# A change to a kernel

A Trainium2 kernel in raw Bass. Each change is traced through the code before it is run; then its result is given, and at the end why.

## The reference

~~~python
import numpy as np
import jax
import jax.numpy as jnp
def _softmax(x, axis=-1):
    return jax.nn.softmax(x, axis=axis)
def _gelu(x):
    return jax.nn.gelu(x, approximate=True)
def _silu(x):
    return jax.nn.silu(x)
def _sigmoid(x):
    return jax.nn.sigmoid(x)
def _layernorm(x, axis=-1, eps=1e-5):
    m = jnp.mean(x, axis=axis, keepdims=True)
    v = jnp.var(x, axis=axis, keepdims=True)
    return (x - m) / jnp.sqrt(v + eps)
def _scatter_add(tgt, idx, src, axis=0):
    return tgt.at[idx].add(src)
def _segment_sum(src, seg, n):
    return jax.ops.segment_sum(src, seg, n)
kernel_name = 'mk_adj_preln_d1_adj_256_5315cd'
def setup_inputs(seed: int = 0):
    np.random.seed(seed)
    _w = jnp.asarray
    def _rec_inputs():
        import jax
        import jax.numpy as jnp
        _gk = jax.random.key(seed)
        x = -0.0005207 + 1.001 * jax.random.normal(jax.random.fold_in(_gk, 1), (8192, 256), jnp.float32)
        _a = jax.random.bernoulli(jax.random.fold_in(_gk, 2), 0.00390625, (8192, 8192))
        adj = _a.astype(jnp.int32)
        return x, adj
    x, adj = _rec_inputs()
    def _L0_gnn_setup():
        import jax, jax.numpy as jnp
        import numpy as np
        N, F_IN, F_OUT = (8192, 256, 256)
        ALPHA = 0.2
        NEG = -9000000000000000.0
        key = jax.random.key(seed)
        k1, k2, k3, k4, k5 = jax.random.split(key, 5)
        h = jax.random.normal(k1, (N, F_IN), dtype=jnp.float32)
        adj = jax.random.randint(k2, (N, N), 0, 2, dtype=jnp.int32)
        W_w = jax.random.normal(k3, (F_IN, F_OUT), dtype=jnp.float32) / np.sqrt(F_IN)
        W_b = jax.random.normal(k4, (F_OUT,), dtype=jnp.float32) * 0.01
        a = jax.random.normal(k5, (2 * F_OUT, 1), dtype=jnp.float32) / np.sqrt(2 * F_OUT)
        return {'h': h, 'adj': adj, 'W_w': W_w, 'W_b': W_b, 'a': a}
    _L0_gnn_all = _L0_gnn_setup()
    _L0_gnn_in = {k: v for k, v in _L0_gnn_all.items() if k in ('W_w', 'W_b', 'a', )}
    del _L0_gnn_all
    return {
        "x": x,
        "adj": adj,
        "L0_gnn_W_w": _L0_gnn_in["W_w"],
        "L0_gnn_W_b": _L0_gnn_in["W_b"],
        "L0_gnn_a": _L0_gnn_in["a"],
    }
def reference(x, adj, L0_gnn_W_w, L0_gnn_W_b, L0_gnn_a):
    import jax
    import jax.numpy as jnp
    def _L0_gnn_ref(h, adj, W_w, W_b, a):
        import jax, jax.numpy as jnp
        import numpy as np
        N, F_IN, F_OUT = (8192, 256, 256)
        ALPHA = 0.2
        NEG = -9000000000000000.0
        Wh = h @ W_w + W_b
        a1 = a[:F_OUT, 0]
        a2 = a[F_OUT:, 0]
        e = jax.nn.leaky_relu((Wh @ a1)[:, None] + (Wh @ a2)[None, :], negative_slope=ALPHA)
        attention = jnp.where(adj > 0, e, NEG)
        attention = jax.nn.softmax(attention, axis=1)
        h_prime = attention @ Wh
        return h_prime
    h = jnp.maximum(_layernorm(x, axis=-1), 0.0)
    x = x + _L0_gnn_ref(h, adj, L0_gnn_W_w, L0_gnn_W_b, L0_gnn_a)
    return x
_drawn_inputs = setup_inputs
def setup_inputs(seed=0):
    import zlib
    import numpy as np
    out = dict(_drawn_inputs(seed))
    spreads = {}
    factors = {'L0_gnn_W_b': 6.633}
    for name, (base, spread) in spreads.items():
        noise = np.random.default_rng([zlib.crc32(name.encode()), seed]).standard_normal(out[name].shape)
        drawn = base * np.exp(spread * noise) if base else spread * noise
        out[name] = jnp.asarray(drawn.astype(out[name].dtype))
    for name, factor in factors.items():
        out[name] = (out[name] * factor).astype(out[name].dtype)
    return out
~~~

## The kernel

This version passes the check below. Parts that the changes do not touch are left out, as marked.

~~~python
import concourse.bass as bass
from concourse import mybir
from contextlib import ExitStack
from math import log
F32 = mybir.dt.float32
F16 = mybir.dt.float16
BF16 = mybir.dt.bfloat16
I32 = mybir.dt.int32
U8 = mybir.dt.uint8
ALU = mybir.AluOpType
ACT = mybir.ActivationFunctionType
AX = mybir.AxisListType
P = 128
QP = 32
NQ = P // QP
SLOPE = 0.2
GAIN = (1.0 - SLOPE) / SLOPE
EPS = 1e-5
EXPONENT = 0x7F800000
HEADROOM = 2.0 ** 11
TOP_WEIGHT = 2.0 ** -2
SCALE = 2.0 ** 14
TINY = 2.0 ** -100
RSQRT_SEED = float(0x5F3759DF)
ROOT_ABOVE = float(0x1FC00000)
def gat_layer(nc, x, adj, W_w, W_b, a, out):
    N, F = x.shape
    F1 = F + 1
    F2 = F + 2
    NB = N // P
    R = 1024
    NS = N // R
    M = R // P
    H = M // 2
    NC = 4
    Y = NB // NC
    CW = Y // 4
    NI = Y // 2
    NK = NB // 2
    SETS = 8
    SQ = R // QP // SETS
    NSET = NC * SETS
    R8 = 12
    RING = 4
    KF = F // P
    PAIRS = NB // 2
    WH = 6
    GROUPS = [(0, 0, 1, 0), (0, 1, 2, 4)] + [(b // Y, b % Y // 4, b % Y // 4 + 2, b) for b in range(8, NB, 8)]
    STATS_AT = [None, None, (0, 2), (2, 2)] + [(4 * g - 12, 4) for g in range(4, 9)]
    STEPS = 12
    XG = Y
    x_cols = x.rearrange("(a k w c e) f -> a k c w (e f)", a=NQ, k=NC, w=CW, c=QP)
    x_rows = x.rearrange("(s h m p) f -> s h p m f", h=2, m=H, p=P)
    out_rows = out.rearrange("(s h m p) f -> s h p m f", h=2, m=H, p=P)
    adj_v = adj.rearrange("(s n q r) (a k j) -> s n k a r q j", n=SETS, q=SQ, r=QP, a=NQ, k=NC)
    q_dram = nc.dram_tensor("q_rows", [NS, R], F32)
    q_store = q_dram.ap().rearrange("s r -> (s r)").rearrange("(a z c e) -> a c z e", a=NQ, z=NC * CW, c=QP)
    ctx = ExitStack()
    with ctx:
        def sb(name, shape, dt):
            return ctx.enter_context(nc.sbuf_tensor(name, shape, dt))
        def sem(name):
            return ctx.enter_context(nc.semaphore(name))
        X = sb("X", [P, NB, F2], F32)
        X16 = X[:, :, :].bitcast(F16).rearrange("p b (k f) -> p b k f", k=2)
        rows8 = sb("adj_rows8", [P, R8, SQ, 4 * QP * CW], U8)
        cols8 = sb("adj_cols8", [P, 2, CW, R, 4], U8)
        xr = sb("xr", [P, 2, H, F], F32)
        none = sb("rows_without_edge", [P, M], F32)
        part_mean = sb("part_mean", [P, F], F32)
        r_j = sb("r_j", [P, NB], F32)
        r_2 = r_j[:, :].rearrange("p (k e) -> p k e", e=2)
        c_j = sb("c_j", [P, NB], F32)
        sigma = sb("sigma", [P, NB // 2], F32)
        rden = sb("rden", [P, M], F32)
        EB = 2 * RING
        work = sb("work", [P, 2 * RING * R + EB * R + R], F32)
        Wt = work[:, 0:2 * RING * R].rearrange("p (u e i) -> p u e i", u=RING, e=2)
        Et = work[:, 2 * RING * R:(2 * RING + EB) * R].bitcast(F16).rearrange("p (b k i) -> p b k i", b=EB, k=2)
        q_odd = sb("q_odd", [P, R], F32)
        q_bc = [work[:, (2 * RING + EB) * R:], q_odd[:, :]]
        x_in = work[:, 0:NB * F].rearrange("p (b f) -> p b f", b=NB)
        scratch = xr[:, :, :, :].rearrange("p k m f -> p (k m f)")
        hT = cols8[:, 1].rearrange("p w i e -> p (w i e)").bitcast(F32)[:, 0:4 * F].rearrange("p (k c n) -> p k c n", k=2, c=KF)
        hs = scratch[:, 0:KF * PAIRS].rearrange("p (c n) -> p c n", c=KF)
        ones = scratch[:, 512:640]
        a_row = scratch[:, 640:1152].rearrange("p (n f) -> p n f", n=2)
        hb = scratch[:, 640:896]
        prod = scratch[:, 1152:1408]
        st = scratch[:, 1408:1504].rearrange("p (n v) -> p n v", n=XG)
        mv = scratch[:, 1504:1536].rearrange("p (n v) -> p n v", n=XG)
# ... lines 92 to 95 left out
        s_t = scratch[:, 1824:1952].rearrange("p (b n) -> p b n", n=2)
# ... lines 97 to 99 left out
        mean = sb("mean_hw", [P, F], F32)
        Wx = q_odd[:, 0:KF * F2].rearrange("p (k f) -> p k f", k=KF)
        bias = q_odd[:, KF * F2:(KF + 1) * F2]
        ident = q_odd[:, (KF + 1) * F2:(KF + 1) * F2 + P]
        t_j = sb("t_j", [P, NB], F32)
        z_j = sb("z_j", [P, NB], F32)
        q_j = sb("q_j", [P, NB], F32)
# ... lines 107 to 109 left out
        GROUP = [max(g for g in range(len(GROUPS)) if GROUPS[g][3] <= b) for b in range(NB)]
        acc = ctx.enter_context(nc.psum_tensor("acc", [P, M, 512], F32))
        ps_hT = [acc[:, 0, :], acc[:, 1, :]]
        ps_wh = acc[:, 2:2 + WH, :]
        ps_sum = acc[:, 7, 0:1]
        ps_top = acc[:, 0, :]
        ps_mean = acc[:, 1, :]
        s_par = sem("params_loaded")
        s_bias = sem("bias_loaded")
        s_x = [sem(f"x_loaded{k}") for k in range(len(GROUPS))]
        s_rows = [sem(f"adj_loaded{k}") for k in range(R8)]
        s_q0 = sem("first_q_stored")
        s_qst = sem("q_stored")
        s_q = sem("q_loaded")
        s_xr = [sem(f"x_rows_loaded{k}") for k in range(2)]
        s_xb = [sem(f"x_rows_and_bias{k}") for k in range(2)]
        s_out = [sem(f"out_stored{k}") for k in range(2)]
# ... lines 127 to 141 left out
        s_whp = sem("wh_in_psum")
        s_st = sem("s_t_read")
# ... lines 144 to 148 left out
        s_X = sem("X_ready")
# ... lines 150 to 152 left out
        s_dg = sem("extremes_on_diagonal")
        s_top = sem("extremes_of_all_ready")
        s_zt = sem("exponents_ready")
        s_exp = sem("exps_ready")
        s_qn = sem("q_ready")
        s_rf = sem("r_and_sigma_ready")
        s_hb = sem("mean_h_ready")
        s_tot = sem("mean_wh_in_psum")
        s_mean = sem("mean_wh_ready")
        s_T = sem("adj_transposed")
        s_W = sem("products_ready")
        s_M = sem("weights_ready")
        s_H = sem("weights_hi_ready")
        s_E = sem("weights_split")
        s_pe = sem("units_multiplied")
        s_fin = sem("acc_complete")
        s_rden = sem("rden_ready")
        s_ev = sem("acc_read")
        s_pm = sem("mean_part_ready")
        s_mn = sem("means_added")
        NPE = NK - 3
        block = ctx.enter_context(nc.Block())
        @block.sync
        def _(sp):
            def load_x(g):
                k, lo, hi, b = GROUPS[g]
                xk = x_in[:, k * Y:(k + 1) * Y, :].rearrange("p (w e) f -> p w (e f)", e=4)
                for q in range(NQ):
                    sp.dma_start(xk[QP * q:QP * (q + 1), lo:hi], x_cols[q, k][:, lo:hi]).then_inc(s_x[g], 16)
            load_x(0)
            for k in range(KF):
                sp.dma_start(Wx[:, k, 0:F], W_w[k * P:(k + 1) * P, :]).then_inc(s_par, 16)
            for k in range(2):
                sp.dma_start(a_row[:, k, :], a[k * F:(k + 1) * F, :].rearrange("f o -> o f").broadcast_to([P, F])).then_inc(s_par, 16)
            for g in range(1, len(GROUPS)):
                load_x(g)
            sp.dma_start(bias[:, 0:F], W_b.rearrange("(o f) -> o f", o=1).broadcast_to([P, F])).then_inc(s_bias, 16)
            def load_q(s):
                sp.dma_start(q_bc[s % 2], q_dram.ap()[s:s + 1, :].broadcast_to([P, R])).then_inc(s_q, 16)
            def load_xr(s, half):
                sp.dma_start(xr[:, half], x_rows[s, half]).then_inc(s_xr[half], 16)
            def store(s, half):
                sp.dma_start(out_rows[s, half], xr[:, half]).then_inc(s_out[half], 16)
            def store_q(q, lo, hi, done):
                sp.dma_start(q_store[q][:, lo:hi], q_j[QP * q:QP * (q + 1), 4 * lo:4 * hi].rearrange("p (z e) -> p z e", e=4)).then_inc(done, 16)
            NZ = NC * CW
            sp.wait_ge(s_qn, 1)
            store_q(0, 0, NZ // 2, s_q0)
            sp.wait_ge(s_q0, 16)
            load_q(0)
            store_q(0, NZ // 2, NZ, s_qst)
            for q in range(1, NQ):
                store_q(q, 0, NZ, s_qst)
            sp.wait_ge(s_qst, 16 * NQ)
            sp.wait_ge(s_X, NB)
            sp.wait_ge(s_mean, 1)
            for s in range(NS):
                if s + 1 < NS:
                    sp.wait_ge(s_W, NK * s + 1)
                    load_q(s + 1)
                if s:
                    for half in range(2):
                        sp.wait_ge(s_mn, M * s - H * (1 - half))
                        store(s - 1, half)
                for half in range(2):
                    if s:
                        sp.wait_ge(s_out[half], 16 * s)
                    load_xr(s, half)
            for half in range(2):
                sp.wait_ge(s_mn, M * NS - H * (1 - half))
                store(NS - 1, half)
            for half in range(2):
                sp.wait_ge(s_out[half], 16 * NS)
        @block.gpsimd
        def _(pool):
            nc.gpsimd.memset(ident, 0.0).then_inc(s_ident, 1)
            pool.wait_ge(s_ident, 1)
            nc.gpsimd.affine_select(out=ident, in_=ident, compare_op=ALU.not_equal, fill=1.0, base=0,
                                    pattern=[[-1, P]], channel_multiplier=1).then_inc(s_ident, 1)
            def normalise(b):
                pool.wait_ge(s_norm, GROUP[b] + 1)
                nc.gpsimd.tensor_scalar(x_in[:, b, :], x_in[:, b, :], rstd[:, b:b + 1], shift[:, b:b + 1],
                                        ALU.mult, ALU.add).then_inc(s_hp, 1)
            def load_quadrant(n, q):
                s, k, m = n // NSET, n % NSET // SETS, n % SETS
                pool.dma_start(rows8[QP * q:QP * (q + 1), n % R8], adj_v[s, m, k, q]).then_inc(s_rows[n % R8], 16)
            def load_adj(n):
                if n >= R8:
                    pool.wait_ge(s_T, n - R8 + 1)
                for q in range(NQ):
                    load_quadrant(n, q)
            def add_mean(s):
                pool.wait_ge(s_mean, 1)
                for m in range(M):
                    pool.wait_ge(s_ev, M * s + m + 1)
                    if M * s + m:
                        pool.wait_ge(s_mn, M * s + m)
                    nc.gpsimd.tensor_scalar(part_mean[:, :], mean[:, :], none[:, m:m + 1], None, ALU.mult).then_inc(s_pm, 1)
                    pool.wait_ge(s_pm, M * s + m + 1)
                    nc.gpsimd.tensor_tensor(xr[:, m // H, m % H, :], xr[:, m // H, m % H, :], part_mean[:, :], ALU.add).then_inc(s_mn, 1)
            def add_bias(s, half):
                pool.wait_ge(s_xr[half], 16 * s + 16)
                pool.dma_start(xr[:, half], W_b.rearrange("(o m f) -> o m f", o=1, m=1).broadcast_to([P, H, F]),
                               accum_op=ALU.add).then_inc(s_xb[half], 16)
            for b in range(4, NB):
                normalise(b)
                turn, at = divmod(b - 4, 3)
                if at < 2 and 2 * turn + at < NQ * SETS:
                    load_quadrant(*divmod(2 * turn + at, NQ))
            pool.wait_ge(s_q, 16)
            for n in range(SETS, NSET * NS):
                load_adj(n)
                if n >= NSET and n % NSET == R8 + 9:
                    add_mean(n // NSET - 1)
                if n % NSET == 2 * R8 + 3:
                    for half in range(2):
                        add_bias(n // NSET, half)
        @block.scalar
        def _(act):
            act.wait_ge(s_ones, 1)
            nc.scalar.activation(sc[:, 20:21], ones[:, 0:1], ACT.Exp)
            act.wait_ge(s_par, 16 * (KF + 2))
            nc.scalar.activation(prod, Wx[:, 0, 0:F], ACT.Square, accum_out=sc[:, 0:1])
            nc.scalar.activation(X[:, NB - 3, 0:F], Wx[:, 1, 0:F], ACT.Square, accum_out=sc[:, 1:2]).then_inc(s_wsq, 1)
            def normalise(b):
                act.wait_ge(s_norm, GROUP[b] + 1)
                nc.scalar.activation(x_in[:, b, :], x_in[:, b, :], ACT.Relu, scale=rstd[:, b:b + 1],
                                     bias=shift[:, b:b + 1]).then_inc(s_h, 1)
            def copy_hT(p):
                act.wait_ge(s_ht, 2 * p + 2)
                if p >= 2:
                    act.wait_ge(s_whp, 2 * p - 2)
                for c in range(KF):
                    nc.scalar.activation(hT[:, p % 2, c, :], ps_hT[p % 2][:, 2 * c * P:2 * c * P + 2 * P], ACT.Relu,
                                         accum_out=hs[:, c, p:p + 1]).then_inc(s_hT, 1)
            def column_exps(p):
                act.wait_ge(s_tt, p + 1)
                nc.scalar.activation(c_j[:, 2 * p:2 * p + 2], s_t[:, 2 * p:2 * p + 2, 1], ACT.Exp, scale=-1.0,
                                     bias=t_top[:, p:p + 1]).then_inc(s_cexp, 1)
            def x_high(b):
                act.wait_ge(s_cexp, b // 2 + 1)
                nc.scalar.mul(X16[:, b, 0, 0:F], ps_wh[:, b % WH, 0:F], c_j[:, b:b + 1]).then_inc(s_xhi, 1)
            for b in range(4):
                normalise(b)
            copy_hT(0)
            for p in range(PAIRS + 1):
                if p >= 2:
                    x_high(2 * p - 4)
                    x_high(2 * p - 3)
                if p >= 1:
                    column_exps(p - 1)
                if p + 1 < PAIRS:
                    copy_hT(p + 1)
            def product(g, i):
                s, k = g // NC, NI * (g % NC) + i
                if k == 0:
                    act.wait_ge(s_q, 16 * s + 16)
                before = NK * s + k - RING
                if before >= 0:
                    act.wait_ge(s_E, before + 1)
                for e in range(2):
                    ins = nc.scalar.mul(Wt[:, i % RING, e, :], q_bc[s % 2], r_j[:, 2 * k + e:2 * k + e + 1])
                ins.then_inc(s_W, 1)
            def high(g, i):
                s, k = g // NC, NI * (g % NC) + i
                act.wait_ge(s_M, NK * s + k + 1)
                before = NK * s + k - RING
                if before >= 0:
                    row, u = before // NK, before % NK
                    if u >= NK - 2:
                        act.wait_ge(s_fin, M * row + M)
                    else:
                        act.wait_ge(s_pe, NPE * row + max(u, 1))
                at = 2 * (i % RING)
                nc.scalar.mul(Et[:, at:at + 2, 0, :], Wt[:, i % RING], SCALE).then_inc(s_H, 1)
            act.wait_ge(s_zt, 1)
            nc.scalar.activation(q_j[:, :], z_j[:, :], ACT.Exp, scale=-GAIN)
            nc.scalar.activation(sc[:, 9:10], sc[:, 5:6], ACT.Exp, scale=GAIN).then_inc(s_exp, 1)
            act.wait_ge(s_zt, 2)
            nc.scalar.activation(r_j[:, :], t_j[:, :], ACT.Exp, scale=-GAIN)
            nc.scalar.activation(t_fac, t_top, ACT.Exp, scale=-1.0, bias=sc[:, 13:14]).then_inc(s_exp, 1)
            x_high(NB - 2)
            x_high(NB - 1)
            act.wait_ge(s_rf, 1)
            def between_rows(g):
                product(g, 5)
                high(g, 2)
            product(0, 0)
            product(0, 1)
            high(0, 0)
            product(0, 2)
            high(0, 1)
            product(0, 3)
            product(0, 4)
            for g in range(NC * NS):
                for i in range(NI):
                    later, at = divmod(NI * g + i + RING, NI)
                    if g == 0 and i == 0:
# ... lines 351 to 364 left out
        def _(dve):
            steps = [0]
            def step(ins):
                steps[0] += 1
                ins.then_inc(s_chain, 1)
                dve.wait_ge(s_chain, steps[0])
            nc.vector.memset(ones, 1.0).then_inc(s_ones, 1)
            def stats(g, lo, hi):
                b = GROUPS[g][3]
                dve.wait_ge(s_x[g], 16 * NQ)
                for n in range(lo, hi):
                    nc.vector.bn_stats(st[:, b % XG + n, :], x_in[:, b + n, :]).then_inc(s_bn, 1)
            def of_group(g):
                k, lo, hi, b = GROUPS[g]
                return b, 4 * (hi - lo)
            def variances(g, lo, hi):
                b, n = of_group(g)
                dve.wait_ge(s_bn, b + hi)
                for i in range(lo, hi):
                    ins = nc.vector.bn_aggr(mv[:, b % XG + i, :], st[:, b % XG + i, :])
                ins.then_inc(s_var, hi - lo)
            def root_step(g, k):
                b, n = of_group(g)
                a, v, y = newt[:, 0:n], var[:, 0:n], rstd[:, b:b + n]
                mean_x, var_x = mv[:, b % XG:b % XG + n, 0], mv[:, b % XG:b % XG + n, 1]
                if k == 0:
                    dve.wait_ge(s_var, b + n)
                    ins = nc.vector.tensor_scalar(v, var_x, EPS, None, ALU.add)
                else:
                    dve.wait_ge(s_root, (STEPS - 1) * g + k)
                    if k == 1:
                        ins = nc.vector.tensor_scalar(y.bitcast(I32), v.bitcast(I32), -0.5, RSQRT_SEED, ALU.mult, ALU.add)
                    elif k == STEPS - 1:
                        nc.vector.scalar_tensor_tensor(out=shift[:, b:b + n], in0=mean_x, scalar=-1.0, in1=y,
                                                       op0=ALU.mult, op1=ALU.mult).then_inc(s_norm, 1)
                        dve.wait_ge(s_norm, g + 1)
                        return
                    elif k % 3 == 2:
                        ins = nc.vector.scalar_tensor_tensor(out=a, in0=y, scalar=-0.5, in1=y, op0=ALU.mult, op1=ALU.mult)
                    elif k % 3 == 0:
                        ins = nc.vector.tensor_tensor(a, a, v, ALU.mult)
                    else:
                        ins = nc.vector.scalar_tensor_tensor(out=y, in0=a, scalar=1.5, in1=y, op0=ALU.add, op1=ALU.mult)
                ins.then_inc(s_root, 1)
            def read_s_t(p):
                dve.wait_ge(s_whp, 2 * p + 2)
                at = 2 * p % WH
                nc.vector.tensor_copy(s_t[:, 2 * p:2 * p + 2, :], ps_wh[:, at:at + 2, F:F2]).then_inc(s_st, 1)
            def greater_t(p):
                dve.wait_ge(s_st, p + 1)
                nc.vector.tensor_scalar(t_top[:, p:p + 1], s_t[:, 2 * p, 1:2], s_t[:, 2 * p + 1, 1:2], sc[:, 12:13],
                                        ALU.min, ALU.add).then_inc(s_tt, 1)
            def x_low(b):
                dve.wait_ge(s_xhi, b + 1)
                nc.vector.scalar_tensor_tensor(out=X16[:, b, 1, 0:F], in0=ps_wh[:, b % WH, 0:F], scalar=c_j[:, b:b + 1],
                                               in1=X16[:, b, 0, 0:F], op0=ALU.mult, op1=ALU.subtract).then_inc(s_X, 1)
            def inverse_power(o, v, top_value):
                step(nc.vector.tensor_scalar(o.bitcast(I32), v.bitcast(I32), EXPONENT, EXPONENT, ALU.bitwise_and, ALU.bitwise_xor))
                step(nc.vector.tensor_scalar(o, o, top_value, None, ALU.mult))
            def norms_at_once(g):
                b, n = of_group(g)
                variances(g, 0, n)
                for k in range(STEPS):
                    root_step(g, k)
# ... lines 429 to 444 left out
            def bounds():
                dve.wait_ge(s_sq, 1)
                nc.vector.tensor_copy(sc[:, 2:3], ps_sum).then_inc(s_sqr, 1)
                dve.wait_ge(s_sqr, 1)
                step(nc.vector.tensor_scalar(sc[:, 3:4].bitcast(I32), sc[:, 2:3].bitcast(I32), 0.5, ROOT_ABOVE, ALU.mult, ALU.add))
                step(nc.vector.tensor_scalar(sc[:, 3:4], sc[:, 3:4], float(F) ** 0.5, 1.0, ALU.mult, ALU.max))
                inverse_power(sc[:, 8:9], sc[:, 3:4], 2.0 * HEADROOM)
                nc.vector.tensor_scalar(sc[:, 12:13], sc[:, 8:9].bitcast(I32), log(2.0) * 2.0 ** -23, -127.0 * log(2.0), ALU.mult, ALU.add).then_inc(s_lnx, 1)
                dve.wait_ge(s_lnx, 1)
            def norms(p, turn):
                for g in range(2, len(GROUPS)):
                    at, turns = STATS_AT[g]
                    each = 8 // turns
                    n = p - at
                    if turn == 0 and 1 <= n < turns + (g > 2):
                        variances(g, each * n - each, each * n)
                    if turn == 1 and 0 <= n < turns:
                        stats(g, each * n, each * n + each // 2)
                    if turn == 2 and 0 <= n < turns:
                        stats(g, each * n + each // 2, each * n + each)
                    if g == 2 and turn == 4 and n == turns - 1:
                        variances(g, each * n, each * n + each)
                        for k in range(STEPS):
                            root_step(g, k)
                    step_now = 5 * (n - turns) + turn
                    if g > 2 and 0 <= step_now < STEPS:
                        root_step(g, step_now)
            def pair(p):
                norms(p, 0)
                if p >= 1:
                    read_s_t(p - 1)
                norms(p, 1)
                if p >= 1:
                    greater_t(p - 1)
                norms(p, 2)
                if p >= 2:
                    x_low(2 * p - 4)
                norms(p, 3)
                if p >= 2:
                    x_low(2 * p - 3)
                norms(p, 4)
            def bias_s_t():
                dve.wait_ge(s_bias, 16)
                for n in range(2):
                    ins = nc.vector.tensor_tensor_reduce(out=X[:, NB - 1 - n, 0:F], in0=bias[:, 0:F], in1=a_row[:, n, :],
                                                         scale=-SLOPE, scalar=0.0, op0=ALU.mult, op1=ALU.add,
                                                         accum_out=bias[:, F + n:F + n + 1])
                step(ins)
                step(nc.vector.tensor_tensor(sc[:, 24:25], bias[:, F:F + 1], bias[:, F + 1:F + 2], ALU.add))
            def transpose(g, m):
                n = SETS * g + m
                dve.wait_ge(s_rows[n % R8], 16 * NQ * (n // R8 + 1))
                if g > 1:
                    dve.wait_ge(s_M, NI * (g - 1))
                rows = cols8[:, g % 2, :, m * SQ * QP:(m + 1) * SQ * QP, :].rearrange("p w i e -> p w (i e)").bitcast(I32)
                nc.vector.transpose(rows.rearrange("p w (q r) -> p q w r", q=SQ),
                                    rows8[:, n % R8].bitcast(I32).rearrange("p q (w c) -> p q w c", w=CW)).then_inc(s_T, 1)
            first_groups()
            for p in range(PAIRS):
                pair(p)
                if p == 0:
                    bounds()
                if p == PAIRS - SETS - 1:
                    bias_s_t()
                if p >= PAIRS - SETS:
                    transpose(0, p - PAIRS + SETS)
            read_s_t(PAIRS - 1)
            dve.wait_ge(s_st, PAIRS)
            t_in = s_t[:, :, 1]
            nc.vector.tensor_reduce(ext[:, 0:1], t_in, AX.X, ALU.max)
            step(nc.vector.tensor_reduce(sc[:, 4:5], t_in, AX.X, ALU.min))
            nc.vector.tensor_scalar(ext[:, 1:2], sc[:, 4:5], -1.0, None, ALU.mult).then_inc(s_ext, 1)
            greater_t(PAIRS - 1)
            x_low(NB - 4)
            dve.wait_ge(s_extT, 1)
            step(nc.vector.tensor_reduce(sc[0:2, 21:22], ps_top[0:2, 0:P], AX.X, ALU.max))
            nc.vector.tensor_scalar(sc[0:2, 22:24], ident[0:2, 0:2], sc[0:2, 21:22], None, ALU.mult).then_inc(s_dg, 1)
            x_low(NB - 3)
            dve.wait_ge(s_top, 1)
# ... lines 524 to 526 left out
            step(nc.vector.tensor_scalar(z_j[:, :], s_t[:, :, 0], sc[:, 24:25], sc[:, 10:11], ALU.add, ALU.max))
            nc.vector.tensor_scalar(z_j[:, :], z_j[:, :], top[:, 1:2], top[:, 0:1], ALU.min, ALU.add).then_inc(s_zt, 1)
            nc.vector.tensor_scalar(sc[:, 13:14], sc[:, 12:13], top[:, 1:2], None, ALU.subtract)
            nc.vector.tensor_scalar(t_j[:, :], t_in, top[:, 0:1], None, ALU.subtract).then_inc(s_zt, 1)
            dve.wait_ge(s_exp, 1)
            inverse_power(sc[:, 14:15], sc[:, 9:10], TOP_WEIGHT)
            nc.vector.tensor_scalar(q_j[:, :], q_j[:, :], sc[:, 14:15], None, ALU.mult).then_inc(s_qn, 1)
            dve.wait_ge(s_exp, 2)
            nc.vector.tensor_scalar(sigma[:, :], t_fac, sc[:, 14:15], None, ALU.mult)
            for e in range(2):
                ins = nc.vector.tensor_tensor(r_2[:, :, e], r_2[:, :, e], t_fac, ALU.mult)
            ins.then_inc(s_rf, 1)
            dve.wait_ge(s_rf, 1)
            x_low(NB - 2)
            x_low(NB - 1)
            dve.wait_ge(s_hT, KF * PAIRS)
            step(nc.vector.tensor_reduce(h_sum[:, :], hs, AX.X, ALU.add))
            for c in range(KF):
                ins = nc.vector.tensor_scalar(hb[:, c * P:(c + 1) * P], ones, h_sum[:, c:c + 1], 1.0 / N, ALU.mult, ALU.mult)
            ins.then_inc(s_hb, 1)
            dve.wait_ge(s_cexp, PAIRS)
            step(nc.vector.tensor_copy(X16[:, :, 0, F], c_j[:, :]))
            nc.vector.tensor_tensor(X16[:, :, 1, F], c_j[:, :], X16[:, :, 0, F], ALU.subtract).then_inc(s_den, 1)
            dve.wait_ge(s_tot, 1)
            nc.vector.tensor_copy(mean[:, :], ps_mean[:, 0:F]).then_inc(s_mean, 1)
            def weights(g, i):
                k = NI * (g % NC) + i
                dve.wait_ge(s_W, NI * g + i + 1)
                dve.wait_ge(s_T, SETS * (g + 1))
                edges = cols8[:, g % 2, i // 2, :, 2 * (i % 2):2 * (i % 2) + 2].rearrange("p i e -> p e i")
                slot = Wt[:, i % RING]
                nc.vector.scalar_tensor_tensor(out=slot, in0=slot, scalar=sigma[:, k:k + 1], in1=edges,
                                               op0=ALU.max, op1=ALU.min).then_inc(s_M, 1)
            def low(g, i):
                dve.wait_ge(s_H, NI * g + i + 1)
                at = 2 * (i % RING)
                nc.vector.scalar_tensor_tensor(out=Et[:, at:at + 2, 1, :], in0=Wt[:, i % RING], scalar=SCALE,
                                               in1=Et[:, at:at + 2, 0, :], op0=ALU.mult, op1=ALU.subtract).then_inc(s_E, 1)
            def finish(s, half):
                lo = H * half
                dve.wait_ge(s_fin, M * s + (lo + H))
                dve.wait_ge(s_xb[half], 16 * s + 16)
                step(nc.vector.tensor_scalar(rden[:, lo:lo + H], acc[:, lo:lo + H, F], TINY, None, ALU.max))
                if s:
                    dve.wait_ge(s_mn, M * s + (lo + H - M))
                nc.vector.tensor_scalar(none[:, lo:lo + H], rden[:, lo:lo + H], TINY, None, ALU.is_equal)
                nc.vector.reciprocal(rden[:, lo:lo + H], rden[:, lo:lo + H]).then_inc(s_rden, 1)
                dve.wait_ge(s_rden, 2 * s + (half + 1))
                for m in range(lo, lo + H):
                    nc.vector.scalar_tensor_tensor(out=xr[:, half, m - lo, :], in0=acc[:, m, 0:F], scalar=rden[:, m:m + 1],
                                                   in1=xr[:, half, m - lo, :], op0=ALU.mult, op1=ALU.add).then_inc(s_ev, 1)
            def turn(g, m):
                if g + 1 < NC * NS:
                    transpose(g + 1, m)
            def chunk(g):
                for i in range(NI - 1):
                    weights(g, i + 1)
                    low(g, i)
                    turn(g, i)
                turn(g, NI - 1)
                if g + 1 < NC * NS:
                    weights(g + 1, 0)
                low(g, NI - 1)
            def chunk_after_last(g):
                weights(g, 1)
                low(g, 0)
                turn(g, 0)
                weights(g, 2)
                low(g, 1)
                weights(g, 3)
                turn(g, 1)
                finish(g // NC - 1, 0)
                weights(g, 4)
                finish(g // NC - 1, 1)
                weights(g, 5)
                low(g, 2)
                turn(g, 2)
                low(g, 3)
                weights(g, 6)
                turn(g, 3)
                low(g, 4)
                turn(g, 4)
                weights(g, 7)
                low(g, 5)
                turn(g, 5)
                low(g, 6)
                turn(g, 6)
                turn(g, 7)
                weights(g + 1, 0)
                low(g, 7)
            weights(0, 0)
            for g in range(NC * NS):
                if g and g % NC == 0:
                    chunk_after_last(g)
                else:
                    chunk(g)
            for half in range(2):
                finish(NS - 1, half)
                dve.wait_ge(s_ev, M * NS - H * (1 - half))
                for m in range(H * half, H * half + H):
                    nc.vector.scalar_tensor_tensor(out=xr[:, half, m - H * half, :], in0=mean[:, :], scalar=none[:, m:m + 1],
                                                   in1=xr[:, half, m - H * half, :], op0=ALU.mult, op1=ALU.add).then_inc(s_mn, 1)
        @block.tensor
        def _(pe):
            pe.wait_ge(s_ident, 2)
            def transpose_h(p):
                if p >= 2:
                    pe.wait_ge(s_hT, KF * (p - 1))
                for e in range(2):
                    b = 2 * p + e
                    if b < 4:
                        pe.wait_ge(s_h, b + 1)
                    else:
                        pe.wait_ge(s_hp, b - 3)
                    for c in range(KF):
                        ins = nc.tensor.transpose(ps_hT[p % 2][:, (2 * c + e) * P:(2 * c + e + 1) * P], x_in[:, b, c * P:(c + 1) * P], ident)
                    ins.then_inc(s_ht, 1)
            def project(b):
                p, e = b // 2, b % 2
                pe.wait_ge(s_hT, KF * (p + 1))
                if b >= WH:
                    pe.wait_ge(s_X, b - WH + 1)
                for c in range(KF):
                    ins = nc.tensor.matmul(ps_wh[:, b % WH, 0:F2], hT[:, p % 2, c, e * P:(e + 1) * P], Wx[:, c, :],
                                           start=(c == 0), stop=(c == KF - 1))
                ins.then_inc(s_whp, 1)
# ... lines 653 to 658 left out
            pe.wait_ge(s_bound, 1)
            nc.tensor.matmul(ps_sum, ones, sc[:, 16:17], start=True, stop=True).then_inc(s_sq, 1)
            for p in range(1, PAIRS):
                if p + 1 < PAIRS:
                    transpose_h(p + 1)
                for b in (2 * p, 2 * p + 1):
                    if b == 5:
                        pe.wait_ge(s_sqr, 1)
                    project(b)
            pe.wait_ge(s_ext, 1)
            nc.tensor.matmul(ps_top[0:2, 0:P], ext[:, :], ident, start=True, stop=True).then_inc(s_extT, 1)
            pe.wait_ge(s_dg, 1)
            nc.tensor.matmul(ps_top[:, P:P + 2], ones[0:2, :], sc[0:2, 22:24], start=True, stop=True).then_inc(s_top, 1)
            pe.wait_ge(s_hb, 1)
            for c in range(KF):
                ins = nc.tensor.matmul(ps_mean[:, 0:F], hb[:, c * P:(c + 1) * P], Wx[:, c, 0:F], start=(c == 0), stop=(c == 1))
            ins.then_inc(s_tot, 1)
            pe.wait_ge(s_mean, 1)
            pe.wait_ge(s_X, NB)
            pe.wait_ge(s_den, 1)
            def part(m, k, e, n, first=False, last=False):
                return nc.tensor.matmul(acc[:, m, 0:F1], Et[:, 2 * (k % RING) + e, 1 if n == 2 else 0, m * P:(m + 1) * P],
                                        X16[:, 2 * k + e, 1 if n == 1 else 0, 0:F1], start=first, stop=last)
            def first_units(s):
                pe.wait_ge(s_E, NK * s + 2)
                for m in range(M):
                    pe.wait_ge(s_ev, M * s + (m + 1 - M))
                    for k in range(2):
                        for e in range(2):
                            for n in range(3):
                                ins = part(m, k, e, n, first=(k == 0 and e == 0 and n == 0))
                ins.then_inc(s_pe, 1)
            def unit(s, k):
                pe.wait_ge(s_E, NK * s + (k + 1))
                for e in range(2):
                    for m in range(M):
                        for n in range(3):
                            ins = part(m, k, e, n, first=(s == 0 and k == 0 and e == 0 and n == 0))
                return ins
            def last_units(s):
                pe.wait_ge(s_E, NK * s + NK)
                for m in range(M):
                    for k in range(NK - 2, NK):
                        for e in range(2):
                            for n in range(3):
                                ins = part(m, k, e, n, last=(k == NK - 1 and e == 1 and n == 2))
                    ins.then_inc(s_fin, 1)
            unit(0, 0)
            unit(0, 1).then_inc(s_pe, 1)
            for s in range(NS):
                if s:
                    first_units(s)
                for k in range(2, NK - 2):
                    unit(s, k).then_inc(s_pe, 1)
                last_units(s)
_INS = ["x", "adj", "L0_gnn_W_w", "L0_gnn_W_b", "L0_gnn_a"]
def kernel(**inputs):
# ... lines 716 to 720 left out
    for name in _INS:
        arr = np.ascontiguousarray(inputs[name])
        arrays[f"in_{name}"] = arr
        args.append(nc.dram_tensor(f"in_{name}", arr.shape, mybir.dt.from_np(arr.dtype), kind="ExternalInput").ap())
    out = nc.dram_tensor("out", arrays["in_x"].shape, F32, kind="ExternalOutput").ap()
# ... lines 726 to 729 left out
~~~

## The check

Each version is built for the chip and then run in the instruction-level simulator with its race detector on. The run must end, and the outputs must be finite and agree with the reference within bounds. A version can fail by a data race, a semaphore race, a deadlock, NaN or inf, wrong values, a read of memory that it has not written, or a refusal by the build. The simulator fills memory that was never written with NaN and refuses most reads of bytes that still belong to an earlier tile.

## Change 1, to the kernel above

~~~diff
--- before.py
+++ after.py
@@ -48,6 +48,7 @@
     GROUPS = [(0, 0, 1, 0), (0, 1, 2, 4)] + [(b // Y, b % Y // 4, b % Y // 4 + 2, b) for b in range(8, NB, 8)]
     STATS_AT = [None, None, (0, 2), (2, 2)] + [(4 * g - 12, 4) for g in range(4, 9)]
     STEPS = 12
+    AHEAD = 10
     XG = Y
     x_cols = x.rearrange("(a k w c e) f -> a k c w (e f)", a=NQ, k=NC, w=CW, c=QP)
     x_rows = x.rearrange("(s h m p) f -> s h p m f", h=2, m=H, p=P)
@@ -82,6 +83,7 @@
         x_in = work[:, 0:NB * F].rearrange("p (b f) -> p b f", b=NB)
         scratch = xr[:, :, :, :].rearrange("p k m f -> p (k m f)")
         hT = cols8[:, 1].rearrange("p w i e -> p (w i e)").bitcast(F32)[:, 0:4 * F].rearrange("p (k c n) -> p k c n", k=2, c=KF)
+        q_spread = cols8[0:QP, 1].rearrange("p w i e -> p (w i e)").bitcast(F32)[:, 4 * F:4 * F + R].rearrange("p (z c e) -> p z c e", c=QP, e=4)
         hs = scratch[:, 0:KF * PAIRS].rearrange("p (c n) -> p c n", c=KF)
         ones = scratch[:, 512:640]
         a_row = scratch[:, 640:1152].rearrange("p (n f) -> p n f", n=2)
@@ -114,6 +116,7 @@
         ps_sum = acc[:, 7, 0:1]
         ps_top = acc[:, 0, :]
         ps_mean = acc[:, 1, :]
+        ps_q = acc[:, 6:8, :]
         s_par = sem("params_loaded")
         s_bias = sem("bias_loaded")
         s_x = [sem(f"x_loaded{k}") for k in range(len(GROUPS))]
@@ -156,10 +159,16 @@
         s_exp = sem("exps_ready")
         s_qn = sem("q_ready")
         s_rf = sem("r_and_sigma_ready")
+        s_qm = sem("first_q_spread")
+        s_qp = sem("first_q_in_psum")
         s_hb = sem("mean_h_ready")
         s_tot = sem("mean_wh_in_psum")
         s_mean = sem("mean_wh_ready")
         s_T = sem("adj_transposed")
+        s_W0 = sem("first_blocks_products_ready")
+        s_M0 = sem("first_blocks_weights_ready")
+        s_H0 = sem("first_blocks_hi_ready")
+        s_E0 = sem("first_blocks_split")
         s_W = sem("products_ready")
         s_M = sem("weights_ready")
         s_H = sem("weights_hi_ready")
@@ -200,6 +209,7 @@
             store_q(0, 0, NZ // 2, s_q0)
             sp.wait_ge(s_q0, 16)
             load_q(0)
+            sp.wait_ge(s_q, 16)
             store_q(0, NZ // 2, NZ, s_qst)
             for q in range(1, NQ):
                 store_q(q, 0, NZ, s_qst)
@@ -207,22 +217,25 @@
             sp.wait_ge(s_X, NB)
             sp.wait_ge(s_mean, 1)
             for s in range(NS):
-                if s + 1 < NS:
-                    sp.wait_ge(s_W, NK * s + 1)
-                    load_q(s + 1)
                 if s:
                     for half in range(2):
                         sp.wait_ge(s_mn, M * s - H * (1 - half))
                         store(s - 1, half)
+                if s + 1 < NS:
+                    sp.wait_ge(s_W, NK * s + NK // 2)
+                    load_q(s + 1)
                 for half in range(2):
                     if s:
                         sp.wait_ge(s_out[half], 16 * s)
                     load_xr(s, half)
-            for half in range(2):
-                sp.wait_ge(s_mn, M * NS - H * (1 - half))
-                store(NS - 1, half)
-            for half in range(2):
-                sp.wait_ge(s_out[half], 16 * NS)
+            sp.wait_ge(s_mn, M * NS - H)
+            store(NS - 1, 0)
+            sp.wait_ge(s_mn, M * NS - 1)
+            sp.dma_start(out_rows[NS - 1, 1][:, 0:H - 1], xr[:, 1, 0:H - 1]).then_inc(s_out[1], 16)
+            sp.wait_ge(s_mn, M * NS)
+            sp.dma_start(out_rows[NS - 1, 1][:, H - 1:H], xr[:, 1, H - 1:H]).then_inc(s_out[1], 16)
+            sp.wait_ge(s_out[0], 16 * NS)
+            sp.wait_ge(s_out[1], 16 * NS + 16)
         @block.gpsimd
         def _(pool):
             nc.gpsimd.memset(ident, 0.0).then_inc(s_ident, 1)
@@ -257,10 +270,10 @@
             for b in range(4, NB):
                 normalise(b)
                 turn, at = divmod(b - 4, 3)
-                if at < 2 and 2 * turn + at < NQ * SETS:
+                if at < 2 and 2 * turn + at < NQ * AHEAD:
                     load_quadrant(*divmod(2 * turn + at, NQ))
             pool.wait_ge(s_q, 16)
-            for n in range(SETS, NSET * NS):
+            for n in range(AHEAD, NSET * NS):
                 load_adj(n)
                 if n >= NSET and n % NSET == R8 + 9:
                     add_mean(n // NSET - 1)
@@ -285,6 +298,10 @@
                 for c in range(KF):
                     nc.scalar.activation(hT[:, p % 2, c, :], ps_hT[p % 2][:, 2 * c * P:2 * c * P + 2 * P], ACT.Relu,
                                          accum_out=hs[:, c, p:p + 1]).then_inc(s_hT, 1)
+            def read_s_t(p):
+                act.wait_ge(s_whp, 2 * p + 2)
+                at = 2 * p % WH
+                nc.scalar.copy(s_t[:, 2 * p:2 * p + 2, :], ps_wh[:, at:at + 2, F:F2]).then_inc(s_st, 1)
             def column_exps(p):
                 act.wait_ge(s_tt, p + 1)
                 nc.scalar.activation(c_j[:, 2 * p:2 * p + 2], s_t[:, 2 * p:2 * p + 2, 1], ACT.Exp, scale=-1.0,
@@ -296,13 +313,15 @@
                 normalise(b)
             copy_hT(0)
             for p in range(PAIRS + 1):
+                if p >= 1:
+                    read_s_t(p - 1)
                 if p >= 2:
                     x_high(2 * p - 4)
                     x_high(2 * p - 3)
+                if p + 1 < PAIRS:
+                    copy_hT(p + 1)
                 if p >= 1:
                     column_exps(p - 1)
-                if p + 1 < PAIRS:
-                    copy_hT(p + 1)
             def product(g, i):
                 s, k = g // NC, NI * (g % NC) + i
                 if k == 0:
@@ -337,11 +356,23 @@
             def between_rows(g):
                 product(g, 5)
                 high(g, 2)
-            product(0, 0)
-            product(0, 1)
-            high(0, 0)
+            q_first = ps_q.rearrange("p h i -> p (h i)")
+            def first_product(b, q, done):
+                nc.scalar.mul(Wt[:, b // 2, b % 2, :], q, r_j[:, b:b + 1]).then_inc(done, 1)
+            def first_high(b, made, count, done):
+                act.wait_ge(made, count)
+                nc.scalar.mul(Et[:, b, 0, :], Wt[:, b // 2, b % 2, :], SCALE).then_inc(done, 1)
+            act.wait_ge(s_qp, 1)
+            first_product(0, q_first, s_W0)
+            first_product(1, q_first, s_W)
+            first_high(0, s_M0, 1, s_H0)
+            act.wait_ge(s_q, 16)
+            first_product(2, q_bc[0], s_W0)
+            first_high(1, s_M, 1, s_H)
+            first_product(3, q_bc[0], s_W)
+            first_high(2, s_M0, 2, s_H0)
+            first_high(3, s_M, 2, s_H)
             product(0, 2)
-            high(0, 1)
             product(0, 3)
             product(0, 4)
             for g in range(NC * NS):
@@ -406,10 +437,6 @@
                     else:
                         ins = nc.vector.scalar_tensor_tensor(out=y, in0=a, scalar=1.5, in1=y, op0=ALU.add, op1=ALU.mult)
                 ins.then_inc(s_root, 1)
-            def read_s_t(p):
-                dve.wait_ge(s_whp, 2 * p + 2)
-                at = 2 * p % WH
-                nc.vector.tensor_copy(s_t[:, 2 * p:2 * p + 2, :], ps_wh[:, at:at + 2, F:F2]).then_inc(s_st, 1)
             def greater_t(p):
                 dve.wait_ge(s_st, p + 1)
                 nc.vector.tensor_scalar(t_top[:, p:p + 1], s_t[:, 2 * p, 1:2], s_t[:, 2 * p + 1, 1:2], sc[:, 12:13],
@@ -471,12 +498,10 @@
                         root_step(g, step_now)
             def pair(p):
                 norms(p, 0)
-                if p >= 1:
-                    read_s_t(p - 1)
                 norms(p, 1)
+                norms(p, 2)
                 if p >= 1:
                     greater_t(p - 1)
-                norms(p, 2)
                 if p >= 2:
                     x_low(2 * p - 4)
                 norms(p, 3)
@@ -508,7 +533,6 @@
                     bias_s_t()
                 if p >= PAIRS - SETS:
                     transpose(0, p - PAIRS + SETS)
-            read_s_t(PAIRS - 1)
             dve.wait_ge(s_st, PAIRS)
             t_in = s_t[:, :, 1]
             nc.vector.tensor_reduce(ext[:, 0:1], t_in, AX.X, ALU.max)
@@ -531,6 +555,11 @@
             dve.wait_ge(s_exp, 1)
             inverse_power(sc[:, 14:15], sc[:, 9:10], TOP_WEIGHT)
             nc.vector.tensor_scalar(q_j[:, :], q_j[:, :], sc[:, 14:15], None, ALU.mult).then_inc(s_qn, 1)
+            dve.wait_ge(s_qn, 1)
+            Z = R // (4 * QP)
+            q_in = q_j[0:QP, 0:4 * Z].rearrange("p (z o e) -> p z o e", o=1, e=4).broadcast_to([QP, Z, QP, 4])
+            diagonal = ident[0:QP, 0:QP].rearrange("p (z c e) -> p z c e", z=1, e=1).broadcast_to([QP, Z, QP, 4])
+            nc.vector.tensor_tensor(q_spread, q_in, diagonal, ALU.mult).then_inc(s_qm, 1)
             dve.wait_ge(s_exp, 2)
             nc.vector.tensor_scalar(sigma[:, :], t_fac, sc[:, 14:15], None, ALU.mult)
             for e in range(2):
@@ -547,6 +576,9 @@
             dve.wait_ge(s_cexp, PAIRS)
             step(nc.vector.tensor_copy(X16[:, :, 0, F], c_j[:, :]))
             nc.vector.tensor_tensor(X16[:, :, 1, F], c_j[:, :], X16[:, :, 0, F], ALU.subtract).then_inc(s_den, 1)
+            dve.wait_ge(s_qp, 1)
+            for m in range(AHEAD - SETS):
+                transpose(1, m)
             dve.wait_ge(s_tot, 1)
             nc.vector.tensor_copy(mean[:, :], ps_mean[:, 0:F]).then_inc(s_mean, 1)
             def weights(g, i):
@@ -576,12 +608,14 @@
                     nc.vector.scalar_tensor_tensor(out=xr[:, half, m - lo, :], in0=acc[:, m, 0:F], scalar=rden[:, m:m + 1],
                                                    in1=xr[:, half, m - lo, :], op0=ALU.mult, op1=ALU.add).then_inc(s_ev, 1)
             def turn(g, m):
-                if g + 1 < NC * NS:
+                if g + 1 < NC * NS and SETS * g + m >= AHEAD - SETS:
                     transpose(g + 1, m)
             def chunk(g):
                 for i in range(NI - 1):
-                    weights(g, i + 1)
-                    low(g, i)
+                    if NI * g + i > 0:
+                        weights(g, i + 1)
+                    if NI * g + i > 1:
+                        low(g, i)
                     turn(g, i)
                 turn(g, NI - 1)
                 if g + 1 < NC * NS:
@@ -614,18 +648,45 @@
                 turn(g, 7)
                 weights(g + 1, 0)
                 low(g, 7)
-            weights(0, 0)
+            def first_weights(b, made, count, done):
+                dve.wait_ge(made, count)
+                dve.wait_ge(s_T, SETS)
+                k, e = b // 2, b % 2
+                nc.vector.scalar_tensor_tensor(out=Wt[:, k, e, :], in0=Wt[:, k, e, :], scalar=sigma[:, k:k + 1],
+                                               in1=cols8[:, 0, 0, :, b], op0=ALU.max, op1=ALU.min).then_inc(done, 1)
+            def first_low(b, made, count, done):
+                dve.wait_ge(made, count)
+                nc.vector.scalar_tensor_tensor(out=Et[:, b, 1, :], in0=Wt[:, b // 2, b % 2, :], scalar=SCALE, in1=Et[:, b, 0, :],
+                                               op0=ALU.mult, op1=ALU.subtract).then_inc(done, 1)
+            first_weights(0, s_W0, 1, s_M0)
+            first_weights(1, s_W, 1, s_M)
+            first_low(0, s_H0, 1, s_E0)
+            first_weights(2, s_W0, 2, s_M0)
+            first_low(1, s_H, 1, s_E)
+            first_weights(3, s_W, 2, s_M)
+            first_low(2, s_H0, 2, s_E0)
+            first_low(3, s_H, 2, s_E)
             for g in range(NC * NS):
                 if g and g % NC == 0:
                     chunk_after_last(g)
                 else:
                     chunk(g)
-            for half in range(2):
-                finish(NS - 1, half)
-                dve.wait_ge(s_ev, M * NS - H * (1 - half))
-                for m in range(H * half, H * half + H):
-                    nc.vector.scalar_tensor_tensor(out=xr[:, half, m - H * half, :], in0=mean[:, :], scalar=none[:, m:m + 1],
-                                                   in1=xr[:, half, m - H * half, :], op0=ALU.mult, op1=ALU.add).then_inc(s_mn, 1)
+            def finish_last(m):
+                dve.wait_ge(s_fin, M * (NS - 1) + m + 1)
+                if m % H == 0:
+                    dve.wait_ge(s_xb[m // H], 16 * NS)
+                step(nc.vector.tensor_scalar(rden[:, m:m + 1], acc[:, m, F:F1], TINY, None, ALU.max))
+                nc.vector.tensor_scalar(none[:, m:m + 1], rden[:, m:m + 1], TINY, None, ALU.is_equal)
+                step(nc.vector.reciprocal(rden[:, m:m + 1], rden[:, m:m + 1]))
+                row = xr[:, m // H, m % H, :]
+                nc.vector.scalar_tensor_tensor(out=row, in0=mean[:, :], scalar=none[:, m:m + 1], in1=row,
+                                               op0=ALU.mult, op1=ALU.add).then_inc(s_pm, 1)
+                dve.wait_ge(s_pm, M * (NS - 1) + m + 1)
+                nc.vector.scalar_tensor_tensor(out=row, in0=acc[:, m, 0:F], scalar=rden[:, m:m + 1], in1=row,
+                                               op0=ALU.mult, op1=ALU.add).then_inc(s_mn, 1)
+            dve.wait_ge(s_mn, M * (NS - 1))
+            for m in range(M):
+                finish_last(m)
         @block.tensor
         def _(pe):
             pe.wait_ge(s_ident, 2)
@@ -669,6 +730,12 @@
             nc.tensor.matmul(ps_top[0:2, 0:P], ext[:, :], ident, start=True, stop=True).then_inc(s_extT, 1)
             pe.wait_ge(s_dg, 1)
             nc.tensor.matmul(ps_top[:, P:P + 2], ones[0:2, :], sc[0:2, 22:24], start=True, stop=True).then_inc(s_top, 1)
+            pe.wait_ge(s_qm, 1)
+            pe.wait_ge(s_X, NB - 4)
+            for h in range(2):
+                ins = nc.tensor.matmul(ps_q[:, h, :], ones[0:QP, :], q_spread[:, 4 * h:4 * h + 4].rearrange("p z c e -> p (z c e)"),
+                                       start=True, stop=True)
+            ins.then_inc(s_qp, 1)
             pe.wait_ge(s_hb, 1)
             for c in range(KF):
                 ins = nc.tensor.matmul(ps_mean[:, 0:F], hb[:, c * P:(c + 1) * P], Wx[:, c, 0:F], start=(c == 0), stop=(c == 1))
@@ -688,13 +755,15 @@
                             for n in range(3):
                                 ins = part(m, k, e, n, first=(k == 0 and e == 0 and n == 0))
                 ins.then_inc(s_pe, 1)
+            def block_of_unit(k, e, first=False):
+                for m in range(M):
+                    for n in range(3):
+                        ins = part(m, k, e, n, first=(first and n == 0))
+                return ins
             def unit(s, k):
                 pe.wait_ge(s_E, NK * s + (k + 1))
-                for e in range(2):
-                    for m in range(M):
-                        for n in range(3):
-                            ins = part(m, k, e, n, first=(s == 0 and k == 0 and e == 0 and n == 0))
-                return ins
+                block_of_unit(k, 0)
+                return block_of_unit(k, 1)
             def last_units(s):
                 pe.wait_ge(s_E, NK * s + NK)
                 for m in range(M):
@@ -703,8 +772,15 @@
                             for n in range(3):
                                 ins = part(m, k, e, n, last=(k == NK - 1 and e == 1 and n == 2))
                     ins.then_inc(s_fin, 1)
-            unit(0, 0)
-            unit(0, 1).then_inc(s_pe, 1)
+            pe.wait_ge(s_E0, 1)
+            pe.wait_ge(s_W, 1)
+            block_of_unit(0, 0, True)
+            pe.wait_ge(s_E, 1)
+            block_of_unit(0, 1)
+            pe.wait_ge(s_E0, 2)
+            block_of_unit(1, 0)
+            pe.wait_ge(s_E, 2)
+            block_of_unit(1, 1).then_inc(s_pe, 1)
             for s in range(NS):
                 if s:
                     first_units(s)
~~~

### Trace

1. The hunks, in order.
- Constant `AHEAD = 10`.
- `q_spread`, a view of `cols8[0:QP,1]`, floats 1024..2047.
- `ps_q`, banks 6 and 7.
- Semaphores `s_qm`, `s_qp`, `s_W0`, `s_M0`, `s_H0`, `s_E0`.
- SP: waits for `s_q` after `load_q(0)`; moves `load_q(s+1)` after the stores, behind `NK*s + 16`; splits the last store in two.
- Pool: 10 sets loaded early.
- ACT: takes `read_s_t`, reorders `copy_hT` and `column_exps`, issues the first four blocks singly.
- DVE: loses `read_s_t`, builds `q_spread`, runs `transpose(1,0..1)` early, gains `first_weights`, `first_low`, `finish_last`.
- PE: two matmuls into `ps_q`, and a per-block start.

2. Bytes of `q_spread`. N=8192, so NB=64, Y=16, CW=4, and `cols8[:,1]` has 4·1024·4 = 16384 bytes, or 4096 floats. `hT` takes floats 0..1023, and `q_spread` takes 1024..2047. They are disjoint and in bounds.

3. Does the spread give the right q? Node index inside quadrant a is z·128+c·4+e, stored from `q_j[32a+c, 4z+e]`. Row 0 needs a=0, z=0..7. With Z=8, `q_in[p,z,·,e]=q_j[p,4z+e]`, and `diagonal` keeps p==c. A sum over 32 partitions through `ones[0:QP,:]` puts q[z,c,e] on every output partition. Half h covers z=4h..4h+3, 512 columns, one bank. The operands have three free dimensions at most. `q_j` is waited for through `s_qn`; `ident` was already used by PE before `s_extT`, which DVE awaited. The values agree.

4. Who last used banks 6 and 7? `ps_wh` bank is 2+b%6: b=58 gives 6, b=59 gives 7; 60..63 use 2..5. PE waits `s_X >= 60`, and the 60th increment is `x_low(59)`. It follows `x_high(59)`, which follows ACT's `read_s_t(29)` on the in-order ACT queue. The remaining `x_low(60..63)` and `x_high(62..63)` touch banks 2..5. ACT reads `ps_q` in `first_product(0)` and `(1)`; PE's next write to 6 and 7 is `block_of_unit(0,0,True)`, behind `pe.wait_ge(s_W, 1)`, which is incremented by `first_product(1)`. Both reads are covered.

5. Could `first_product` overwrite live `x_in`? `Wt` aliases it. The old wait was `s_q`; now ACT waits `s_qp`, raised after every `transpose_h` on PE. The Trainium skill (TensorE) says matmuls start and complete in program order, so these reads are over. `q_bc[0]` is still behind `act.wait_ge(s_q, 16)` for blocks 2 and 3.

6. Early `transpose(1,0)` and `(1,1)` write, for each w, floats w·1024+0..255. This overlaps `hT` and `q_spread`. `dve.wait_ge(s_qp, 1)` comes after all projections and both q matmuls. Rows: n=8,9 wait `s_rows[8]`, `s_rows[9]` for 64. Pool's loop b=4..63 has turns 0..19 with two quadrants each, indices 0..39, exactly 4·10; loading resumes at n=10. `turn` skips 8g+m<2, so no set is transposed twice and `s_T` keeps its meaning: 10 before chunk 0, 16 after its turns.

7. First blocks, counts. ACT: b0 gives `s_W0`=1, b1 gives `s_W`=1, b2 gives `s_W0`=2, b3 gives `s_W`=2, `product(0,2)` gives 3. DVE: `s_M0` 1,2; `s_M` 1,2. Highs and lows count alike. Interleaving: `first_high(0)` needs `s_M0` 1; `first_low(0)` needs `s_H0` 1; `first_weights(2)` needs `s_W0` 2, issued before `first_high(1)`; `first_low(2)` needs `first_high(2)`, which needs `s_M0` 2. No cycle. In `chunk(0)`, i=0 skips both, i=1 does only `weights(0,2)`, i=2 does `weights(0,3)` and `low(0,2)`; i=6 does `weights(0,7)` and `low(0,6)`. `product(0,4)` waits `s_E` 1, which follows `first_low(0)` and `(1)`. Edges: `cols8[:,0,0,:,b]` equals w=0, e=b for b=0..3, as in `weights`. PE starts each of the 8 banks once, in block 0; `s_pe` gets 1 after unit 1 and 29 by unit 29, equal to `NPE`. The ACT loop body is partly left out; the products and highs before it are the same set as formerly.

8. Does moving `read_s_t` to ACT create a cycle? At trip p ACT waits `s_whp` 2p. PE's `project(2p-1)` needs `s_X` 2p-6, from `x_low(2p-7)` in `pair(p-2)`, which needs ACT trip p-2 only. At p=3, PE's `project(6)` needs `x_low(0)`, from `pair(2)`, whose `greater_t(1)` needs `read_s_t(1)` on ACT trip 2. Last trip p=32: `read_s_t(31)` gives `s_st` 32, then DVE's `greater_t(31)` gives `s_tt` 32 for `column_exps(31)`. Moving `copy_hT` ahead is harmless: it needs `transpose_h(p+1)`, issued before `project(2p)`. The ring reuse of a bank remains behind `s_X`, and ACT's s_t read precedes its `x_high`. Reading PSUM from ACT is legal.

9. SP order. At s=0, `s_W >= 16` needs sets through n=18, while Pool halts at n=27 in `add_bias`; all required sets are loaded, so `load_xr(0)` comes. At s=1, `s_mn >= 8` needs `add_mean(0)` at n=53, which needs `s_T` 42, reached by `turn(4,1)`; `load_q(2)` follows `s_W >= 48`, when row 0's products on `q_bc[0]` are done. Row 2 waits for it and nothing before it does. `load_q(1)` overwrites `Wx` and `ident` only after `s_mean`, hence after the q and mean matmuls.

10. The ending. DVE waits `s_mn` 56, so Pool's last `s_pm`, 56, is past; DVE then raises `s_pm` to 57..64 and waits 57+m. Pool has no later wait on either. `s_fin` waits are 57+m, so DVE reads bank m while PE is in later banks. `none[:,m]` is written before the stepped reciprocal, and the Trainium skill (PSUM page) calls the VectorE queue strict FIFO; the stepped wait places an intervening completed op before the read. `s_xb` is waited at m=0 and m=4 for 128. Does losing `s_ev` in row 7 starve anyone? PE's largest wait is 56, met by rows 0..6. `s_mn` 60, 63, 64 match half 0, three rows of half 1, and the last. `s_out[1]` ends at 112+32=144=16·8+16; only the full total is waited for.

11. Weighing. `first_groups` and `kernel` are partly left out and untouched by the diff. No fault was found. The riskiest access is PE's reuse of banks 6 and 7 for q and then for accumulation, closed by `pe.wait_ge(s_X, NB - 4)` and `pe.wait_ge(s_W, 1)`. Next is the early transpose over `hT`, closed by `dve.wait_ge(s_qp, 1)`. The forecast is a pass.

Verdict before the run: it passes the check (chance of passing: 87 in 100).

### Result

The version passed the check. It also gave the right result on a Trainium2 chip.

## Why change 1 passed

A near version failed with a data race:

~~~text
RaceCondition: Single-core race (core 0)
WRITE(adj_cols8) without proper synchronization with prior op READ(adj_cols8) which is PE instruction #260, but this WRITE is only synchronized with PE instructions through #259.
Prior Instruction I-7309 :  PE Matmult wait:S[X_ready]>=60 out=[dt.float32@acc_set+3072:[[4096, 128], [1, 512]]] in=[dt.float32@adj_cols8_set+5120:[[8192, 32], [1, 512]], dt.float32@xr_set+512:[[2048, 32], [1, 128]]] start_tensor_calc=True stop_tensor_calc=True tile_size=(32, 128) tile_position=(0, 0) 
[cut]
~~~

From that version to this one:

~~~diff
--- before.py
+++ after.py
@@ -577,4 +577,5 @@
             step(nc.vector.tensor_copy(X16[:, :, 0, F], c_j[:, :]))
             nc.vector.tensor_tensor(X16[:, :, 1, F], c_j[:, :], X16[:, :, 0, F], ALU.subtract).then_inc(s_den, 1)
+            dve.wait_ge(s_qp, 1)
             for m in range(AHEAD - SETS):
                 transpose(1, m)
@@ -773,4 +774,5 @@
                     ins.then_inc(s_fin, 1)
             pe.wait_ge(s_E0, 1)
+            pe.wait_ge(s_W, 1)
             block_of_unit(0, 0, True)
             pe.wait_ge(s_E, 1)
~~~

The easiest place to break is the early `transpose(1, m)`. `q_spread` is floats 1024 to 2047 of `cols8[:, 1]`, and `transpose(1, 0)` with `transpose(1, 1)` writes floats 0 to 255 of each 1024-float strip, so strip 1 hits 1024 to 1279. The first q matmul reads 1024 to 1535. In the near version no DVE wait before those transposes followed that matmul; `s_tot` came only afterwards.

The message prints the reader: PE #260, operand `adj_cols8_set+5120` (4096 + 1024), output `acc_set+3072` (bank 6), with the write ordered only through #259. The writer is not named; it is likely `transpose(1, 0)`. The rule comes from the message: the write needs a wait that covers #260. `dve.wait_ge(s_qp, 1)` supplies it, since `s_qp` rises on the second q matmul, and the Trainium skill on TensorE says matmuls complete in program order.

The other added line, `pe.wait_ge(s_W, 1)`, orders the reads of `ps_q` by `first_product(0)` and `(1)` before `block_of_unit(0, 0, True)` writes banks 6 and 7. `s_E0` alone reaches that only indirectly: `first_low(0)`, which raises it, is issued on DVE after the `s_W` wait of `first_weights(1)`, and `first_high(0)` is issued on ACT after `first_product(1)`. That line missing alone was not run.

The trace in hindsight. Step 6 decided it: it found the early transposes overlapping `hT` and `q_spread` and closed that with `dve.wait_ge(s_qp, 1)`, the line whose absence raced. Step 4 closed the `ps_q` banks with `pe.wait_ge(s_W, 1)`. Step 11 ranked the banks above the transpose; the only near run shown failed at the transpose. Step 7 rested in part on an ACT loop whose body is partly left out, and step 11 notes `first_groups` and `kernel` as partly unseen. The pass and the chip run settle that no deadlock arises from the moved `read_s_t`, the SP order or the new ending.

To carry over. When a change moves a write earlier onto bytes that also hold a new temporary, find that temporary's last reader and check that the writing engine waits, directly or through another engine, on a semaphore raised by the reading instruction or, for a compute read, by a later compute instruction of the same engine. A wait covering only the previous instruction of the reading engine is not enough.
